# A change to a kernel

A Trainium2 kernel in raw Bass. Each change is traced through the code before it is run; then its result is given, and at the end why.

## The kernel

This version passes the check below. Parts that the changes do not touch are left out, as marked.

~~~python
import math
from contextlib import ExitStack
import numpy as np
import concourse.bass as bass
from concourse import mybir
F32 = mybir.dt.float32
F32R = mybir.dt.float32r
I32 = mybir.dt.int32
I8 = mybir.dt.int8
U32 = mybir.dt.uint32
ALU = mybir.AluOpType
ACT = mybir.ActivationFunctionType
X = mybir.AxisListType.X
ds = bass.ds
P = 128
B, T, C = 4, 512, 512
H, N = 32, 16
Q = 64
NCH = T // Q
G = C // P
TT = T // P
NT = B * TT
E = 4
# ... lines 24 to 32 left out
SHRINKS = np.linspace(0.4, 1.0, 16).astype(np.float32)[10:]
NS = len(SHRINKS)
# ... lines 35 to 40 stand in the diff
    pass
def bc(ap, *shape):
    return ap.to_broadcast([P, *shape])
def allocate(nc, ctx):
    k = Shared()
    def sb(name, shape, dt=F32):
        return ctx.enter_context(nc.sbuf_tensor(name, [P, *shape], dt))
# ... lines 48 to 57 left out
    k.W = [ctx.enter_context(nc.psum_tensor(f"work{i}", [P, 512], F32)) for i in range(4)]
    k.A = [ctx.enter_context(nc.psum_tensor(f"scores{i}", [P, 512], F32)) for i in range(4)]
    def dram(name, shape, dt=F32):
        return nc.dram_tensor(name, shape, dt).ap()
    k.rkvg = dram("rkvg", [4, B, G, P, T])
# ... lines 63 to 65 left out
    k.fc_deq = dram("fc_deq", [HID, C])
    k.proj_deq = dram("proj_deq", [C, HID])
    return k
def allocate_time_mix(nc, ctx, k):
    def sb(name, shape, dt=F32):
        return ctx.enter_context(nc.sbuf_tensor(name, [P, *shape], dt))
    k.wb = sb("wb", [G, Q])
    k.wkv = sb("wkv", [H, N])
# ... lines 74 to 79 stand in the diff
    def __init__(self, nc, ctx):
        def sem(kind):
            return ctx.enter_context(nc.semaphore("q_" + kind))
        self.w_loaded0, self.w_loaded1, self.stored, self.consts = sem("w_loaded0"), sem("w_loaded1"), sem("stored"), sem("consts")
        self.base_step, self.scaled, self.a_ready, self.t_ready = sem("base_step"), sem("scaled"), sem("a_ready"), sem("t_ready")
        self.d_ready, self.sq_ready, self.err_ready = sem("d_ready"), sem("sq_ready"), sem("err_ready")
# ... lines 86 to 98 stand in the diff
        self.d = [sb(f"d{i}", [qb, BLK]) for i in range(2)]
        if y_of is None:
            self.y = sb("y", [qb, BLK])
        self.err, self.cand = sb("err", [NS, qb]), sb("cand", [NS, qb])
        self.base = [sb(f"base{i}", [qb]) for i in range(2)]
        self.rbase = [sb(f"rbase{i}", [qb]) for i in range(2)]
        self.amax, self.least, self.pick = sb("amax", [qb]), sb("least", [qb]), sb("pick", [qb])
        self.scale, self.rscale = sb("scale", [qb]), sb("rscale", [qb])
    def signals(self, s):
        self.w_loaded0, self.w_loaded1, self.stored, self.consts = s.w_loaded0, s.w_loaded1, s.stored, s.consts
# ... lines 109 to 113 left out
    def magnitudes(self, j):
# ... lines 115 to 128 left out
    def store(self, sp, dst, n):
        sp.wait_ge(self.deq_ready, n + 1 + self.DEQ)
        sp.dma_start(dst, self.out(n).rearrange("p b e -> p (b e)")).then_inc(self.stored, 16)
# ... lines 132 to 169 left out
    def round_clip(self, dve, n):
        v = self.nc.vector
        dve.wait_ge(self.y_ready, n + 1 + self.Y)
        v.tensor_scalar(self.out(n), self.out(n), float(QMAX), -float(QMAX), ALU.min, ALU.max).then_inc(self.rounded, 1)
        dve.wait_ge(self.rounded, 2 * n + 1)
        v.tensor_scalar(self.out(n), self.out(n), MAGIC, MAGIC, ALU.add, ALU.subtract).then_inc(self.rounded, 1)
# ... lines 176 to 192 left out
    def to_base(self, pool, n, j):
# ... lines 194 to 196 left out
        self.nc.gpsimd.tensor_tensor(self.magnitudes(j), self.w[j][:], bc(self.rbase[j][:].unsqueeze(2), self.blocks, BLK), ALU.mult).then_inc(self.scaled, 1)
    def to_grid(self, pool, n, j):
        pool.wait_ge(self.pick_step, 6 * n + 6 + self.PICK)
        if self.y_of is None:
            pool.wait_ge(self.stored, 16 * n + self.STORED)
        self.nc.gpsimd.tensor_tensor(self.out(n), self.w[j][:], bc(self.rscale[:].unsqueeze(2), self.blocks, BLK), ALU.mult).then_inc(self.y_ready, 1)
    def from_grid(self, pool, n):
        pool.wait_ge(self.rounded, 2 * n + 2)
        self.nc.gpsimd.tensor_tensor(self.out(n), self.out(n), bc(self.scale[:].unsqueeze(2), self.blocks, BLK), ALU.mult).then_inc(self.deq_ready, 1)
PROJ_NEXT = [("q_base", 2), ("ln",), ("tr",), ("xt",), ("xx",), ("mix", 4), ("mix", 5), ("q_mag", 2)]
PROJ_FIRST = [("ln",), ("tr",), ("xt",), ("xx",), ("weights",), ("mix", 4), ("mix", 5), ("q_base", 2), ("q_mag", 2)]
PROJ_STEPS = [
    ("proj", 0), ("q_shrink", 0, 0), ("mix", 2), ("q_shrink", 0, 1), ("evac", 0, 0), ("q_shrink", 0, 2), ("proj", 1), ("mix", 3),
    ("evac", 0, 1), ("q_shrink", 0, 3), ("ln",), ("evac", 1, 0), ("q_shrink", 0, 4),
    ("evac", 1, 1), ("q_shrink", 0, 5), ("tr",), ("proj", 2), ("xt",), ("q_base", 1), ("q_pick", 0), ("q_grid", 0),
    ("q_mag", 1), ("xx",), ("mix", 4), ("q_round", 0), ("q_shrink", 1, 0), ("evac", 2, 0), ("q_deq", 0), ("proj", 3),
    ("q_shrink", 1, 1), ("evac", 2, 1), ("q_shrink", 1, 2), ("mix", 5), ("evac", 3, 0), ("q_shrink", 1, 3),
# ... lines 214 to 229 stand in the diff
        head_of, lam_of = sb("head_of", [8]), sb("lam_of", [G, 8])
        tok = sb("tok", [P], I32, p=NT)
# ... lines 232 to 234 left out
        onehot, prefix, slot_e = sb("onehot", [E, NT]), sb("prefix", [E, NT]), sb("slot_e", [E, NT])
        ones16 = sb("ones16", [NT])
        counts = sb("counts", [2, E])
# ... lines 238 to 273 stand in the diff
                sp.wait_ge(xT_filled, 4 * b + 4)
                sp.dma_start(xt[:], x_v[ds(b, 1)].rearrange("o p t c -> p (o t) c")).then_inc(x_loaded, 16)
            def load_w(i):
                sp.dma_start(w_nat[i][:], weights[i].rearrange("(g p) i -> p g i", p=P)).then_inc(w_in[i], 16)
            def load_tile(b, j):
                q.load(sp, w_v[ds(2 * b + j, 1)].rearrange("o p x -> p (o x)"), 2 * b + j, j)
            def zero_rows(b):
                sp.dma_start(sorted_v[ds(b, 1)].rearrange("o p t d -> p (o t) d"),
                             zeros[:].unsqueeze(1).to_broadcast([P, SLOT_TILES // B, C])).then_inc(zeroed, 16)
            def store(b, m):
# ... lines 284 to 290 stand in the diff
                store(b, 0)
                store(b, 1)
                if more:
                    load_tile(b + 1, 0)
# ... lines 295 to 304 stand in the diff
                load_w(i)
            load_tile(0, 0)
            load_tile(0, 1)
            load_w(4)
            sp.dma_start(k.bo[:], a["bo"].partition_broadcast(P)).then_inc(bo_in, 16)
            sp.wait_ge(zeros_ready, 1)
# ... lines 311 to 319 stand in the diff
        def _(pool):
# ... lines 321 to 355 left out
            g.memset(xT[:, :, 0:1], 0.0).then_inc(xT_zero, 1)
# ... lines 357 to 364 stand in the diff
                        q.to_base(pool, 2 * b + arg[0], arg[0] % 2)
                    elif step == "q_grid":
                        q.to_grid(pool, 2 * b + arg[0], arg[0])
                    elif step == "q_deq":
# ... lines 369 to 374 left out
        def _(act):
            s = nc.scalar
            def weight_copies(lo, hi):
                for u in range(lo, hi):
                    w, ic = divmod(u, G)
                    dst = wo if w == 4 else wt[w]
                    act.wait_ge(wt_filled, u + 1)
                    s.activation(dst[:, ic, :], k.W[u % 4][:], ACT.Copy).then_inc(wt_done, 1)
            def steps(b, script):
                for step, *arg in script:
# ... lines 385 to 388 left out
                    elif step == "ln":
                        act.wait_ge(stat_step, 9 * b + 9 + 9)
                        s.activation(std[:], mv[:, :, 1], ACT.Sqrt, bias=k.eps[:, 0:1]).then_inc(std_ready, 1)
                    elif step == "xt":
                        for ic in range(G):
                            act.wait_ge(xT_filled, 4 * b + 4 + ic + 1 + 4)
                            act.wait_ge(mixed, 16 * b + 16 + 16)
# ... lines 396 to 407 stand in the diff
            act.dma_start(lam_all[:], a["time_decay"].partition_broadcast(P)).then_inc(heads_in, 16)
            act.dma_start(u_all[:], a["time_faaaa"].partition_broadcast(P)).then_inc(heads_in, 16)
            act.sem_inc(proj_filled, 16)
            act.sem_inc(proj_done, 8)
# ... lines 412 to 422 left out
                s.activation(k.wm[:, hp, :], dpos[:], ACT.Exp, scale=lam_pair[:, hp:hp + 1]).then_inc(tables, 1)
# ... lines 424 to 430 stand in the diff
            done = [0]
# ... lines 432 to 536 left out
        def _(pe):
            t = nc.tensor
            def weight_transposes(lo, hi):
                for u in range(lo, hi):
                    w, ic = divmod(u, G)
                    if ic == 0:
                        pe.wait_ge(w_in[w], 16)
                    if u >= 4:
                        pe.wait_ge(wt_done, u - 3)
                    for oc in range(G):
                        if w == 2:
                            m = t.matmul(k.W[u % 4][:, P * oc:P * oc + P], w_nat[w][:, oc, P * ic:P * ic + P],
                                         centre[:], start=True, stop=True)
                        else:
                            m = t.transpose(k.W[u % 4][:, P * oc:P * oc + P], w_nat[w][:, oc, P * ic:P * ic + P], k.ident[:])
                    m.then_inc(wt_filled, 1)
            def steps(b, script):
                for step, *arg in script:
                    if step == "tr":
                        pe.wait_ge(xn_ready, 4 * b + 4 + 4)
                        for ic in range(G):
                            if not (isinstance(b, int) and b < 0):
                                pe.wait_ge(proj_done, 16 * b + 4 + ic + 1 + 8)
                            for tt in range(TT):
                                m = t.transpose(k.A[ic][:, P * tt:P * tt + P], xt[:, tt, P * ic:P * ic + P], k.ident[:])
                            m.then_inc(xT_filled, 1)
                    elif step == "weights":
# ... lines 564 to 569 stand in the diff
                        banks = (k.W, k.A)[m % 2]
                        for oc in range(G):
                            pe.wait_ge(proj_done, 16 * b + 4 * m - 8 + oc + 1 + 8)
                            if m == 3 and not (isinstance(b, int) and b == B - 1):
                                pe.wait_ge(xT_ready, 4 * b + 4 + oc + 1)
# ... lines 575 to 577 left out
                            mm.then_inc(proj_filled, 1)
            pe.sem_inc(xT_filled, 4)
            pe.wait_ge(const_step, N_CONST)
            pe.wait_ge(eid_ready, 1)
            t.transpose(k.W[2][:, 0:NT], eid_row[:], k.ident[0:NT, 0:NT]).then_inc(small_mm, 1)
            pe.wait_ge(vecs_in, 16 * 10)
            t.transpose(k.W[3][:, 0:10 * G], vecs[:], k.ident[0:10 * G, 0:10 * G]).then_inc(small_mm, 1)
            pe.wait_ge(tot_ready, 1)
            t.matmul(k.W[1][:, 0:E], tri[:], tiles[:], start=True, stop=True).then_inc(small_mm, 1)
            t.matmul(k.W[1][:, E:2 * E], ones[:], tiles[:], start=True, stop=True).then_inc(small_mm, 1)
            pe.wait_ge(cols_ready, 1)
            t.matmul(k.W[0][:, 0:G], centre[:], k.cols[:, BV, :], start=True, stop=True).then_inc(small_mm, 1)
            steps(-1, PROJ_FIRST)
            pe.wait_ge(wt_done, WO)
# ... lines 592 to 600 stand in the diff
        ahead = word.endswith("+")
        name = word.rstrip("+")
        kind = name.rstrip("0123456789_")
# ... lines 604 to 614 stand in the diff
    sqr1_1 ysq2 kbd1+ vbd1+ pos1_3 sqr1_2 ysq3 turn0 grstd2 turn1 pos1_4 turn2 grstd3 turn3 mag0+ sqr1_3 turn4 sqr1_4 pos1_5
    vn0+ kbd2+ sqr1_5 pos0_0+ pos0_1+ uT0+ sqr0_0+ vn1+ pos0_2+ sqr0_1+ kbd3+ pos0_3+ vbd2+ pos0_4+ rstd turn5 turn6 turn7
# ... lines 617 to 623 stand in the diff
    err0_5+ zn0+ gated0+ sums0_4+ kn3+ sums0_5+ attm3_0+ pick0+
""")
PE_ORDER = order("""
    sc3 vT3 var1 u3 y2 kT0+ y3 turn0 var2 sc0+ var3 turn1 turn2 turn3 turn4 vT0+ sc1+ wo0 u0+ vT1+ wo1 wo2 kT1+ wo3 turn5
# ... lines 628 to 638 stand in the diff
            return ctx.enter_context(nc.semaphore("at_" + name))
        rkv, gate = two("u_rkv", [3, T]), two("u_gate", [T])
        rw = two("rw", [T])
        def part(zone, i, n):
            return zone[:, n * i:n * i + n]
        rm = [part(zone_hi, i, 4 * T).rearrange("p (j c t) -> p j c t", j=4, c=NCH) for i in range(2)]
        attm = [part(zone_hi, 2 + i, 4 * T).rearrange("p (c j t) -> p c j t", c=NCH, j=4) for i in range(2)]
        kbd = [part(zone_lo, i, 2 * T).rearrange("p (c a t) -> p c a t", c=NCH, a=2) for i in range(2)]
# ... lines 647 to 659 stand in the diff
        kn_filled, kn_ready, vn_filled, vn_ready = sem("kn_filled"), sem("kn_ready"), sem("vn_filled"), sem("vn_ready")
        u_filled, u_ready, scanned = sem("u_filled"), sem("u_ready"), sem("scanned")
        y_filled, yc_ready, sq_ready, var_filled, gvar_ln, grstd = sem("y_filled"), sem("yc_ready"), sem("sq_ready"), sem("var_filled"), sem("gvar_ln"), sem("grstd")
        zn_ready, gated = sem("zn_ready"), sem("gated")
        wo_filled, x_loaded, xb_ready, x1_ready, x1_stored = sem("wo_filled"), sem("x_loaded"), sem("xb_ready"), sem("x1_ready"), sem("x1_stored")
        stat_step, var_ln, rstd_ready, h_ready, slots_now = sem("stat_step"), sem("var_ln"), sem("rstd_ready"), sem("h_ready"), sem("slots_now")
        turned, at_hi_ready, at_lo_ready = sem("turned"), sem("at_hi_ready"), sem("at_lo_ready")
        rows_left = sem("rows_left")
        x_v = a["x"].rearrange("b (t p) c -> b p t c", p=P)
        x1_v = k.x1.rearrange("(b t p) c -> b p t c", b=B, p=P)
# ... lines 670 to 676 stand in the diff
        def at_place(t, u):
# ... lines 678 to 682 left out
        def bank_of(kind, g, x=0):
            return k.W[ring[(kind, g, x)] % 4]
        def program(eng, script, step):
            for kind, i, ahead in script:
                if ahead:
                    step(-1, 0, kind, i)
            with eng.Fori(0, B - 1) as b:
                for kind, i, ahead in script:
                    step(b, b + 1 if ahead else b, kind, i)
# ... lines 692 to 722 stand in the diff
                    done(sp, x1_stored, 16 * b)
                    sp.sem_inc(passed, 1)
                    sp.dma_start(xb[:], x_v[ds(b, 1)].rearrange("o p t c -> p (o t) c")).then_inc(x_loaded, 16)
                elif kind == "st_x":
                    done(sp, x1_ready, 4 * b + 4)
# ... lines 728 to 734 stand in the diff
                sp.dma_start(raw(4 * i, 4), fc_v[i]).then_inc(fc_in[i], 16)
            done(sp, x1_stored, 16 * B)
            sp.wait_ge(q.stored, 16 * 4 * B + q.STORED)
        @block.gpsimd
        def _(pool):
            g_ = nc.gpsimd
            def step(body, b, kind, i):
                g = i[0] if i else 0
                U, p = 4 * b + g, g % 2
                n = N0 + 2 * b + g
                if kind == "rw":
                    pool.wait_ge(loaded[p], 48 * (2 * b + g // 2 + 1))
                    done(pool, y_filled, U - 1)
                    g_.tensor_tensor(rw[p][:].rearrange("p (c t) -> p c t", t=Q), rkv[p][:, 0, :].rearrange("p (c t) -> p c t", t=Q),
                                     bc(k.wb[:, g:g + 1, :], NCH, Q), ALU.mult).then_inc(rw_ready, 1)
                elif kind == "tobase":
                    q.to_base(pool, n, i[0])
                elif kind == "grid":
                    q.to_grid(pool, n, i[0])
                elif kind == "deq":
                    q.from_grid(pool, n)
                elif kind == "xbias":
                    pool.wait_ge(x_loaded, 16 * b + 16)
                    g_.tensor_tensor(xb[:], xb[:], k.bo[:].unsqueeze(1).to_broadcast([P, TT, C]), ALU.add).then_inc(xb_ready, 1)
                elif kind == "scat":
                    g_.tensor_copy(slot_now[:], k.slot[:, ds(4 * b, 4)]).then_inc(slots_now, 1)
                    pool.wait_ge(slots_now, 5 * b + 1)
                    for t in range(TT):
                        done(pool, h_ready, 4 * b + t + 1)
                        if t:
                            pool.wait_ge(slots_now, 5 * b + t + 1)
# ... lines 766 to 771 stand in the diff
            pool.sem_inc(rows_left, EARLIER)
            pool.sem_inc(rw_ready, EARLIER)
            program(pool, POOL_ORDER, step)
        @block.scalar
        def _(act):
            s = nc.scalar
            for x in (kbd_ready, vbd_ready, vn_ready, u_ready, yc_ready, sq_ready, gvar_ln, grstd):
                act.sem_inc(x, EARLIER)
            s.preload_act_table_set("natural_log_exp_and_others")
            def step(body, b, kind, i):
# ... lines 782 to 784 left out
                if kind == "turn":
                    if last(body):
# ... lines 787 to 789 left out
                        s.activation(at_place(at_hi, u), four(k.A[u % 4]), ACT.Copy).then_inc(at_hi_ready, 1)
# ... lines 791 to 820 left out
                elif kind == "ysq":
                    done(act, y_filled, U + 1)
                    done(act, gated, U - 1)
                    s.activation(yc[p][:], bank_of("y", g)[:], ACT.Copy).then_inc(yc_ready, 1)
                    done(act, var_filled, U)
                    s.activation(sq[:], bank_of("y", g)[:], ACT.Square).then_inc(sq_ready, 1)
                elif kind == "grstd":
                    done(act, var_filled, U + 1)
                    done(act, zn_ready, U)
                    s.activation(grstd_t[:], bank_of("var", g)[:], ACT.Ln, bias=k.eps[:, 1:2]).then_inc(gvar_ln, 1)
                    done(act, gvar_ln, U + 1)
                    s.activation(grstd_t[:], grstd_t[:], ACT.Exp, scale=-0.5).then_inc(grstd, 1)
                elif kind == "rstd":
                    act.wait_ge(stat_step, 9 * b + 9)
                    s.activation(ln_var[:], mv[:, :, 1], ACT.Ln, bias=k.eps[:, 0:1]).then_inc(var_ln, 1)
                    act.wait_ge(var_ln, b + 1)
                    done(act, h_ready, 4 * b)
                    s.activation(rstd[:], ln_var[:], ACT.Exp, scale=-0.5).then_inc(rstd_ready, 1)
            program(act, ACT_ORDER, step)
# ... lines 840 to 847 stand in the diff
                g = i[0] if i else 0
                U, p = 4 * b + g, g % 2
                n = N0 + 2 * b + g
                if kind == "turn":
                    if last(body):
                        u = i[0]
# ... lines 854 to 859 stand in the diff
                    q.difference(dve, n, g, i[1])
# ... lines 861 to 901 left out
                    v.tensor_tensor(xb[:, t, :], bank_of("wo", 0, t)[:], xb[:, t, :], ALU.add).then_inc(x1_ready, 1)
# ... lines 903 to 917 left out
        def _(pe):
# ... lines 919 to 925 left out
            def bank(body, kind, g, x=0):
                at = ring[(kind, g, x)]
# ... lines 928 to 940 left out
            def step(body, b, kind, i):
# ... lines 942 to 991 left out
                elif kind == "var":
                    w = bank(body, "var", g)
                    done(pe, sq_ready, U + 1)
                    t_.matmul(w[:], k.j16[:], sq[:], start=True, stop=True).then_inc(var_filled, 1)
                elif kind == "turn":
                    if last(body):
                        u = i[0]
                        pe.wait_ge(raw_in, 16 * E)
# ... lines 1000 to 1006 left out
                elif kind == "wo":
                    t = i[0]
                    done(pe, gated, 4 * b + 4)
                    w = bank(body, "wo", 0, t)
                    tok = slice(P * t, P * t + P)
# ... lines 1012 to 1017 stand in the diff
    for kind, i, ahead in PE_ORDER:
        if kind in ("kT", "vT"):
            uses += [({"kT": "kn", "vT": "vn"}[kind], i[0], x, ahead) for x in range(2)]
        elif kind in ("u", "y", "var"):
            uses.append((kind, i[0], 0, ahead))
        elif kind == "wo":
            uses.append((kind, 0, i[0], ahead))
    assert len(uses) % 4 == 0
    return uses
# ... lines 1027 to 1033 stand in the diff
""")
SEARCH_ACT = order("""
    gap mag pos0 gap pos1 gap sqr0 pos2 gap sqr1 pos3 gap sqr2 pos4 gap sqr3 pos5 gap sqr4 gap sqr5
""")
def search_steps(script, gap):
    out = []
    for n in reversed(range(B)):
        at = SEARCH_PERIOD * n
        for kind, i, _ in script:
# ... lines 1043 to 1047 left out
def experts(nc, k, at_hi, at_lo, fc_hi, fc_lo, raw, raw_t, w_proj, signals, fc_in, pj_in, scattered):
    ctx = ExitStack()
    with ctx:
        def two(name, shape, dt=F32):
            return [ctx.enter_context(nc.sbuf_tensor(f"{name}{i}", [P, *shape], dt)) for i in range(2)]
        def sem(name):
            return ctx.enter_context(nc.semaphore("ex_" + name))
        N0 = 4 * B
        hn, gu, yo = two("ex_h", [C]), two("ex_gu", [C]), two("ex_y", [C])
        hh, hl, gh, gl = two("ex_hT_hi", [4, P], F32R), two("ex_hT_lo", [4, P], F32R), two("ex_guT_hi", [4, P], F32R), two("ex_guT_lo", [4, P], F32R)
        loaded, stored = [sem(f"loaded{i}") for i in range(2)], [sem(f"stored{i}") for i in range(2)]
        fc_filled, fc_hi_ready, fc_lo_ready = sem("fc_filled"), sem("fc_hi_ready"), sem("fc_lo_ready")
# ... lines 1060 to 1066 stand in the diff
        early_banks = [k.A[3], k.A[2], k.A[1], k.A[0], k.W[3], k.W[2]]
        h_v = k.h_sorted.rearrange("(t p) d -> t p d", p=P)
# ... lines 1069 to 1077 left out
        block = ctx.enter_context(nc.Block())
        @block.sync
        def _(sp):
# ... lines 1081 to 1084 left out
            sp.wait_ge(scattered, 64 * B)
# ... lines 1086 to 1109 left out
        def _(pool):
# ... lines 1111 to 1118 left out
        def _(pe):
# ... lines 1120 to 1172 left out
        def _(act):
# ... lines 1174 to 1185 left out
            def search(gap):
# ... lines 1187 to 1218 left out
        def _(dve):
# ... lines 1220 to 1228 left out
            def search(gap):
# ... lines 1230 to 1257 left out
FT = FB // P
NBLK = B * T // FB
LAG = 2
def ffn(nc, k, out, fc_hi, fc_lo, pj_hi, pj_lo, raw_t, raw_at, pj_in):
    ctx = ExitStack()
    with ctx:
        def sb(name, shape, dt=F32):
            return ctx.enter_context(nc.sbuf_tensor("ff_" + name, [P, *shape], dt))
        def sem(name):
            return ctx.enter_context(nc.semaphore("ff_" + name))
        xs = [sb(f"x{i}", [FT, C]) for i in range(2)]
        yg = sb("y", [FT, C])
        place = [raw_at]
        def late(name, shape, dt=F32):
            at = place[0]
# ... lines 1273 to 1278 left out
        stats, mv, std, rstd, pause = sb("stats", [FT, 6]), sb("mv", [FT, 2]), sb("std", [FT]), sb("rstd", [FT]), sb("pause", [1])
        x_in, x_out, y_in = [sem(f"x_in{i}") for i in range(2)], [sem(f"x_out{i}") for i in range(2)], sem("y_in")
# ... lines 1281 to 1294 left out
        block = ctx.enter_context(nc.Block())
        @block.sync
        def _(sp):
# ... lines 1298 to 1309 left out
        def _(pool):
# ... lines 1311 to 1318 left out
        def _(act):
# ... lines 1320 to 1354 left out
        def _(dve):
# ... lines 1356 to 1419 left out
        def _(pe):
# ... lines 1421 to 1428 left out
            def proj(g):
# ... lines 1430 to 1481 left out
def decoder_block(nc, a, out):
    with ExitStack() as ctx:
        k = allocate(nc, ctx)
# ... lines 1485 to 1508 stand in the diff
                experts(nc, k, at_hi, at_lo, fc_hi, fc_lo, raw, raw_t, a["w_proj"], signals, fc_in, pj_in, scattered)
            pj_hi, pj_lo = (part.enter_context(nc.sbuf_tensor(n, [P, HC, C], F32R)) for n in ("pj_hi", "pj_lo"))
            ffn(nc, k, out, fc_hi, fc_lo, pj_hi, pj_lo, raw_t, raw_at, pj_in)
_NAMES = {"x": "x", "tok": "itok_BxS_13_99985", "ctx": "ctx_2048", "w_fc": "L0_ffn_w_fc", "w_proj": "L0_ffn_w_proj"}
# ... lines 1513 to 1528 left out
~~~

## The check

Each version is built for the chip and then run in the instruction-level simulator with its race detector on. The run must end, and the outputs must be finite and agree with the reference within bounds. A version can fail by a data race, a semaphore race, a deadlock, NaN or inf, wrong values, a read of memory that it has not written, or a refusal by the build. The simulator fills memory that was never written with NaN and refuses most reads of bytes that still belong to an earlier tile.

## Change 1, to the kernel above

~~~diff
--- before.py
+++ after.py
@@ -35,6 +35,7 @@
 QW = 1024
 ROW_AT = 640
 ROW_EX = HID - 2 * ROW_AT
+RAW_BYTES = 16 * 512 * 4
 TINY = 1e-8
 BIG_LAM = 1e30
 class Shared:
@@ -74,6 +75,14 @@
     k.wm = sb("wm", [H // 2, Q])
     k.scan_w = sb("scan_w", [G, 32, NCH - 1])
     k.bo = sb("bo_rows", [C])
+class Area:
+    def __init__(self, nc, at, size):
+        self.nc, self.at, self.end = nc, at, at + size
+    def place(self, name, shape, dt=F32, p=P):
+        t = self.nc.alloc_sbuf_tensor_at(name, [p, *shape], dt, offset=self.at)
+        self.at += math.prod(shape) * (1 if dt == I8 else 4)
+        assert self.at <= self.end, name
+        return t
 VEC_NAMES = ["br", "bk", "bv", "bg", "ln_g", "ln_b", "maa_r", "maa_k", "maa_v", "maa_g"]
 BR, BK, BV, BG, LNG, LNB, MAA = 0, 1, 2, 3, 4, 5, 6
 class QuantSignals:
@@ -86,13 +95,13 @@
         self.pick_step, self.y_ready, self.rounded, self.deq_ready = sem("pick_step"), sem("y_ready"), sem("rounded"), sem("deq_ready")
 class Quant:
     D, ERR, Y, DEQ, PICK, STORED = 2, 2, 2, 1, 12, 16
-    def __init__(self, nc, ctx, k, signals, name, width, magnitudes=2, y_of=None):
+    def __init__(self, nc, place, k, signals, name, width, magnitudes=2, y_of=None):
         self.signals(signals)
         self.nc, self.shrink, self.top, self.off = nc, k.shrink, k.top, k.off
         self.blocks = qb = width // BLK
         self.y_of = y_of
         def sb(kind, shape, dt=F32):
-            return ctx.enter_context(nc.sbuf_tensor(f"{name}_{kind}", [P, *shape], dt))
+            return place(f"{name}_{kind}", shape, dt)
         self.w = [sb(f"w{i}", [qb, BLK]) for i in range(2)]
         self.a = [sb(f"a{i}", [qb, BLK]) for i in range(magnitudes)]
         self.t = [sb(f"t{i}", [qb, BLK], I8) for i in range(2)]
@@ -214,16 +223,33 @@
     ("evac", 3, 1), ("q_shrink", 1, 4), ("q_base", 2), ("q_shrink", 1, 5), ("q_mag", 2), ("q_pick", 1),
     ("q_grid", 1), ("q_round", 1), ("q_deq", 1),
 ]
-PROJ_LAST = [x for x in PROJ_STEPS if x not in PROJ_NEXT]
-def front(nc, k, q, a, wt, wo):
-    ctx = ExitStack()
-    with ctx:
-        def sb(name, shape, dt=F32, p=P):
-            return ctx.enter_context(nc.sbuf_tensor(name, [p, *shape], dt))
+PROJ_LAST = [x for x in PROJ_STEPS if x not in PROJ_NEXT and x not in (("q_round", 1), ("q_deq", 1))]
+PROJ_LAST.insert(PROJ_LAST.index(("evac", 1, 1)) + 1, ("wo",))
+LAST_TILE = 2 * B - 1
+WT_BYTES, X_BYTES, SETUP_BYTES, KEEP_BYTES = 4 * G * C * 4, 24592, 21568, 10592
+TM_BYTES = WT_BYTES + X_BYTES + SETUP_BYTES + KEEP_BYTES
+def front(nc, ctx, block, k, q, a, wo, zone_at, tm_at, first_loads, proj_done, mixed, out_stored, blank, wt_done):
+    if True:
         def sem(name):
             return ctx.enter_context(nc.semaphore(name))
+        zone = Area(nc, zone_at, 2 * RAW_BYTES)
+        projected = Area(nc, tm_at, WT_BYTES)
+        rows = Area(nc, tm_at + WT_BYTES, X_BYTES)
+        setup = Area(nc, tm_at + WT_BYTES + X_BYTES, SETUP_BYTES)
+        keep = Area(nc, tm_at + WT_BYTES + X_BYTES + SETUP_BYTES, KEEP_BYTES)
+        sb = setup.place
         weights = [a["Wr"], a["Wk"], a["Wv"], a["Wg"], a["Wo"]]
-        w_nat = [sb(f"w_nat{i}", [G, C]) for i in range(5)]
+        wt = [projected.place(f"wt{m}", [G, C]) for m in range(4)]
+        w_nat, xm = [None] * 5, [None] * 4
+        for i in (2, 3):
+            w_nat[i] = zone.place(f"w_nat{i}", [G, C])
+        for i in (2, 3):
+            xm[i] = zone.place(f"xm{i}", [G, T])
+        for i in (0, 1):
+            w_nat[i] = zone.place(f"w_nat{i}", [G, C])
+        for i in (0, 1):
+            xm[i] = zone.place(f"xm{i}", [G, T])
+        w_nat[4] = sb("w_nat4", [G, C])
         vecs = sb("vecs", [P], p=10 * G)
         lam_all, u_all = sb("lam_all", [H]), sb("u_all", [H])
         lam_ch, lam_pair, u_pair = sb("lam_ch", [G]), sb("lam_pair", [H // 2]), sb("u_pair", [H // 2])
@@ -238,36 +264,31 @@
         over, tiles = sb("over", [E, NT]), sb("tiles", [E])
         first, off = sb("first", [E]), sb("off", [E])
         slot_f, exp_c, exp_f = sb("slot_f", [NT]), sb("exp_c", [SLOT_TILES, E - 1]), sb("exp_f", [SLOT_TILES])
-        centre, tri, ones, zeros = sb("centre", [P]), sb("tri", [P]), sb("ones", [P]), sb("zeros", [C])
+        centre, tri, ones, zeros = sb("centre", [P]), sb("tri", [P]), sb("ones", [P]), keep.place("zeros", [C])
         t_row, diff, rev = sb("t_row", [Q]), sb("diff", [Q]), sb("rev", [1])
         k128, tile_no = sb("k128", [NT]), sb("tile_no", [SLOT_TILES])
         dpos, dgt, deq0 = sb("dpos", [Q]), sb("dgt", [Q]), sb("deq0", [Q])
         not_first = sb("not_first", [32, NCH - 1])
         w_q, wkv_h, diag_u = sb("w_q", [G]), sb("wkv_h", [H]), sb("diag_u", [H // 2, Q])
-        xt = sb("x_in", [TT, C])
-        stats, mv, std, rstd = sb("stats", [TT, 6]), sb("mv", [TT, 2]), sb("std", [TT]), sb("rstd", [TT])
-        pause = sb("pause", [1])
-        xT = sb("xT", [G, T + 1])
-        xx = sb("xx", [G, T])
-        xm = [sb(f"xm{i}", [G, T]) for i in range(4)]
-        out = [sb(f"proj_out{i}", [T]) for i in range(2)]
+        xt, xT, xx = rows.place("x_in", [TT, C]), rows.place("xT", [G, T + 1]), rows.place("xx", [G, T])
+        out = [keep.place(f"proj_out{i}", [T]) for i in range(G)]
+        stats, mv, std, rstd = (keep.place(n, s) for n, s in (("stats", [TT, 6]), ("mv", [TT, 2]), ("std", [TT]), ("rstd", [TT])))
+        pause = keep.place("pause", [1])
         vecs_in, heads_in, routed_in, bo_in = sem("vecs_in"), sem("heads_in"), sem("routed_in"), sem("bo_in")
         w_in = [sem(f"w_in{i}") for i in range(5)]
         zeros_ready, zeroed, const_step, dve_step = sem("zeros_ready"), sem("zeroed"), sem("const_step"), sem("dve_step")
-        wt_filled, wt_done = sem("wt_filled"), sem("wt_done")
+        wt_filled = sem("wt_filled")
         small_mm, lam_exp, tables, lam_ready, eid_ready = sem("small_mm"), sem("lam_exp"), sem("tables"), sem("lam_ready"), sem("eid_ready")
         cols_ready, tot_ready, small_read = sem("cols_ready"), sem("tot_ready"), sem("small_read")
         x_loaded, stat_step, std_ready, rstd_ready, xn_ready = sem("x_loaded"), sem("stat_step"), sem("std_ready"), sem("rstd_ready"), sem("xn_ready")
         xT_filled, xT_ready, xx_ready, xT_zero = sem("xT_filled"), sem("xT_ready"), sem("xx_ready"), sem("xT_zero")
-        mixed, proj_filled, proj_done = sem("mixed"), sem("proj_filled"), sem("proj_done")
-        out_stored = [sem(f"out_stored{i}") for i in range(2)]
+        proj_filled = sem("proj_filled")
         x_v = a["x"].rearrange("b (t p) c -> b p t c", p=P)
         w_v = a["w_fc"].rearrange("(n p r) i -> n p (r i)", p=P, r=2)
         deq_v = k.fc_deq.rearrange("(n p r) i -> n p (r i)", p=P, r=2)
         sorted_v = k.h_sorted.rearrange("(n t p) d -> n p t d", n=B, p=P)
         N_CONST = 21
         WO = 4 * G
-        block = ctx.enter_context(nc.Block())
         @block.sync
         def _(sp):
             def load_x(b):
@@ -284,7 +305,7 @@
                 for oc in range(G):
                     sp.wait_ge(proj_done, 16 * b + 4 * m + oc + 1 + 8)
                     dst = k.rkvg[m, ds(b, 1), oc].rearrange("o p t -> p (o t)")
-                    sp.dma_start(dst, out[oc % 2][:]).then_inc(out_stored[oc % 2], 16)
+                    sp.dma_start(dst, out[oc][:]).then_inc(out_stored[oc], 16)
             def batch(b, more):
                 if more:
                     load_x(b + 1)
@@ -295,10 +316,12 @@
                 store(b, 2)
                 zero_rows(b)
                 q.store(sp, deq_v[ds(2 * b, 1)].rearrange("o p x -> p (o x)"), 2 * b)
+                if not more:
+                    first_loads(sp)
                 store(b, 3)
                 if more:
                     load_tile(b + 1, 1)
-                q.store(sp, deq_v[ds(2 * b + 1, 1)].rearrange("o p x -> p (o x)"), 2 * b + 1)
+                    q.store(sp, deq_v[ds(2 * b + 1, 1)].rearrange("o p x -> p (o x)"), 2 * b + 1)
             sp.dma_start(tok[:], a["tok"].rearrange("b (i p) -> (b i) p", p=P)).then_inc(routed_in, 16)
             load_x(0)
             for i in range(4):
@@ -311,9 +334,8 @@
             with sp.Fori(0, B - 1) as b:
                 batch(b, True)
             batch(B - 1, False)
-            for i in range(2):
-                sp.wait_ge(out_stored[i], 16 * (8 * B + 1))
-            sp.wait_ge(q.stored, 16 * 2 * B + q.STORED)
+            for i in range(G):
+                sp.wait_ge(out_stored[i], 16 * (4 * B + 1))
             sp.wait_ge(bo_in, 16)
             sp.wait_ge(zeroed, 16 * B)
         @block.gpsimd
@@ -357,8 +379,11 @@
             q.constants(pool)
             q.init(pool)
             g.memset(zeros[:], 0.0).then_inc(zeros_ready, 1)
+            for i in range(G):
+                pool.sem_inc(out_stored[i], 16)
+            pool.wait_ge(wt_done, WO)
             for i in range(2):
-                pool.sem_inc(out_stored[i], 16)
+                g.memset(w_nat[i][:], 0.0).then_inc(blank, 1)
             def steps(b, script):
                 for step, *arg in script:
                     if step == "q_base":
@@ -396,12 +421,14 @@
                             s.activation(xT[:, ic, 1:T + 1], k.A[ic][:], ACT.Copy).then_inc(xT_ready, 1)
                     elif step == "weights":
                         weight_copies(0, WO)
+                    elif step == "wo":
+                        weight_copies(WO, 5 * G)
                     elif step == "evac":
                         m, half = arg
                         for oc in (2 * half, 2 * half + 1):
                             act.wait_ge(proj_filled, 16 * b + 4 * m + oc + 1 + 16)
-                            act.wait_ge(out_stored[oc % 2], 16 * (8 * b + 2 * m + oc // 2 + 1))
-                            s.activation(out[oc % 2][:], (k.W, k.A)[m % 2][oc][:], ACT.Silu if m == 3 else ACT.Identity,
+                            act.wait_ge(out_stored[oc], 16 * (4 * b + m + 1))
+                            s.activation(out[oc][:], (k.W, k.A)[m % 2][oc][:], ACT.Silu if m == 3 else ACT.Identity,
                                          bias=k.bv_c[:, oc:oc + 1] if m == 2 else k.cols[:, m, oc:oc + 1]).then_inc(proj_done, 1)
             for i, name in enumerate(VEC_NAMES):
                 act.dma_start(vecs[G * i:G * i + G, :], a[name].rearrange("(g p) -> g p", p=P)).then_inc(vecs_in, 16)
@@ -424,7 +451,6 @@
             with act.Fori(0, B - 1) as b:
                 steps(b, PROJ_STEPS)
             steps(B - 1, PROJ_LAST)
-            weight_copies(WO, 5 * G)
         @block.vector
         def _(dve):
             v = nc.vector
@@ -564,6 +590,11 @@
                         pe.wait_ge(cols_ready, 1)
                         pe.wait_ge(small_read, 1)
                         weight_transposes(0, WO)
+                    elif step == "wo":
+                        for i in range(G):
+                            pe.wait_ge(proj_done, 16 * b + i + 1 + 8)
+                        weight_transposes(WO, 5 * G)
+                        pe.wait_ge(wt_done, 5 * G)
                     elif step == "proj":
                         m = arg[0]
                         pe.wait_ge(mixed, 16 * b + 4 * m + 4 + 16)
@@ -592,9 +623,6 @@
             with pe.Fori(0, B - 1) as b:
                 steps(b, PROJ_STEPS)
             steps(B - 1, PROJ_LAST)
-            for i in range(G):
-                pe.wait_ge(proj_done, 16 * (B - 1) + 8 + i + 1 + 8)
-            weight_transposes(WO, 5 * G)
 def order(text):
     steps = []
     for word in text.split():
@@ -604,11 +632,11 @@
         steps.append((kind, [int(x) for x in name[len(kind):].split("_") if x], int(ahead)))
     return steps
 SP_ORDER = order("""
-    ld_rm3 ld_rkv0+ ld_x ld_rkv1+ ld_c ld_rm0+ ld_g2 ld_t0+ ld_g3 ld_rm1+ ld_rkv2+ st_t0 ld_g0+ ld_g1+ ld_rkv3+ ld_rm2+
+    ld_rm3 ld_rkv0+ ld_x ld_rkv1+ ld_c ld_rm0+ ld_g2 ld_t0+ tail+ ld_g3 ld_rm1+ ld_rkv2+ st_t0 ld_g0+ ld_g1+ ld_rkv3+ ld_rm2+
     ld_t1+ st_x st_t1
 """)
 POOL_ORDER = order("""
-    rw0+ tobase0+ rw1+ grid1 deq1 rw2+ tobase1+ scat left rw3+ xbias+ grid0+ deq0+
+    rw0+ tail+ tobase0+ rw1+ grid1 deq1 rw2+ tobase1+ scat left rw3+ xbias+ grid0+ deq0+
 """)
 ACT_ORDER = order("""
     uT1 pos0_5 sqr0_3 vn2 mag1 vbd3 uT2 kbd0+ grstd0 sqr0_4 vbd0+ pos1_0 sqr0_5 pos1_1 ysq1 vn3 uT3 grstd1 sqr1_0 pos1_2
@@ -617,7 +645,7 @@
     turn8 turn9 turn10 turn11 turn12 turn13 turn14 turn15 sqr0_2+ ysq0+
 """)
 DVE_ORDER = order("""
-    err1_0 attm3_1 scan3 err1_1 sums1_0 zn1 err1_2 round0 gated1 base0+ sums1_1 kn0+ sums1_2 attm0_0+ zn2 err1_3 attm0_1+
+    err1_0 attm3_1 scan3 err1_1 sums1_0 zn1 err1_2 round0 gated1 base0+ sums1_1 kn0+ tail+ sums1_2 attm0_0+ zn2 err1_3 attm0_1+
     gated2 zn3 gated3 turn0 err1_4 turn1 attm1_0+ sums1_3 turn2 sums1_4 turn3 err1_5 turn4 res0 sums1_5 err0_0+ err0_1+
     scan0+ pick1 sums0_0+ res1 res2 round1 kn1+ sums0_1+ res3 err0_2+ err0_3+ moments kn2+ base1+ sums0_2+ attm1_1+ h turn5
     turn6 turn7 turn8 turn9 turn10 turn11 turn12 turn13 turn14 turn15 attm2_0+ scan1+ attm2_1+ err0_4+ sums0_3+ scan2+
@@ -628,11 +656,16 @@
     turn6 turn7 turn8 turn9 turn10 turn11 turn12 turn13 turn14 turn15 kT2+ u1+ y0+ vT2+ sc2+ u2+ var0+ kT3+ y1+
 """)
 EARLIER = 64
-def attention(nc, k, q, a, wo, raw, raw_in, zone_hi, zone_lo, at_hi, at_lo, fc_in, scattered):
+def time_mix(nc, k, signals, a, wo, raw, raw_at, raw_in, zone_hi, zone_lo, zone_at, tm_at, at_hi, at_lo, fc_in, scattered):
     ctx = ExitStack()
     with ctx:
-        def sb(name, shape, dt=F32):
-            return ctx.enter_context(nc.sbuf_tensor(name, [P, *shape], dt))
+        late = Area(nc, tm_at, WT_BYTES)
+        search = Area(nc, tm_at + WT_BYTES, X_BYTES)
+        early = Area(nc, tm_at + WT_BYTES + X_BYTES, SETUP_BYTES)
+        small = Area(nc, tm_at + TM_BYTES - 188, 188)
+        q_front = Quant(nc, Area(nc, raw_at, RAW_BYTES).place, k, signals, "q", QW)
+        q = Quant(nc, search.place, k, signals, "p", ROW_AT)
+        sb = early.place
         def two(name, shape, dt=F32):
             return [sb(f"{name}{i}", shape, dt) for i in range(2)]
         def sem(name):
@@ -647,13 +680,12 @@
         vbd = [part(zone_lo, 2 + i, 2 * T).rearrange("p (c a t) -> p c a t", c=NCH, a=2) for i in range(2)]
         kn = [part(zone_lo, 4 + i, 2 * T).rearrange("p (c n) -> p c n", c=NCH) for i in range(2)]
         vn = [part(zone_lo, 6 + i, 2 * T).rearrange("p (c n) -> p c n", c=NCH) for i in range(2)]
-        uT, ssc = sb("uT", [32, NCH - 1]), two("ssc", [32, NCH - 1])
-        yc, sq, grstd_t = two("yc", [T]), sb("sq", [T]), sb("grstd_t", [T])
-        yg = sb("yg", [G, T])
-        xb, h = sb("xb", [TT, C]), sb("h_rows", [TT, C])
-        stats, mv, ln_var, rstd = sb("stats2", [TT, 6]), sb("mv2", [TT, 2]), sb("ln_var2", [TT]), sb("rstd2", [TT])
-        slot_now = sb("slot_now", [TT], U32)
-        pause, pause_p = sb("pause2", [1]), sb("pause_p", [1])
+        uT, *ssc = (search.place(n, [32, NCH - 1]) for n in ("uT", "ssc0", "ssc1"))
+        *yc, sq, grstd_t = (late.place(n, [T]) for n in ("yc0", "yc1", "sq", "grstd_t"))
+        yg, xb, h = (late.place(n, [TT, C]) for n in ("yg", "xb", "h_rows"))
+        stats, mv, ln_var, rstd = (small.place(n, s) for n, s in (("stats2", [TT, 6]), ("mv2", [TT, 2]), ("ln_var2", [TT]), ("rstd2", [TT])))
+        slot_now = small.place("slot_now", [TT], U32)
+        pause, pause_p = small.place("pause2", [1]), small.place("pause_p", [1])
         loaded, gate_in = [sem(f"loaded{i}") for i in range(2)], [sem(f"gate_in{i}") for i in range(2)]
         rm_loaded, blank, passed = [sem(f"rm_loaded{i}") for i in range(2)], sem("blank"), sem("passed")
         kbd_ready, vbd_ready, rw_ready, scores_filled, attm_ready = sem("kbd_ready"), sem("vbd_ready"), sem("rw_ready"), sem("scores_filled"), sem("attm_ready")
@@ -670,7 +702,10 @@
         w_v = a["w_proj"].rearrange("(i p) x -> i p x", p=P)
         deq_v = k.proj_deq.rearrange("(i p) x -> i p x", p=P)
         fc_v = k.fc_deq.rearrange("(i u p) d -> i p u d", u=4, p=P)
+        fc_rows = k.fc_deq.rearrange("(n p r) i -> n p (r i)", p=P, r=2)
         N0 = 2 * B
+        proj_done, mixed, wt_done = sem("proj_done"), sem("mixed"), sem("wt_done")
+        out_stored = [sem(f"out_stored{i}") for i in range(G)]
         block = ctx.enter_context(nc.Block())
         def last(body):
             return isinstance(body, int) and body == B - 1
@@ -692,31 +727,53 @@
             for kind, i, ahead in script:
                 if not ahead:
                     step(B - 1, B - 1, kind, i)
+        def load_unit(sp, b, g):
+            for m in (1, 2, 0):
+                sp.dma_start(rkv[g % 2][:, m, :], k.rkvg[m, ds(b, 1), g].rearrange("o p t -> p (o t)")).then_inc(loaded[g % 2], 16)
+        def load_blocks(sp, b, g):
+            for j in range(4):
+                sp.dma_start(rm[g % 2][32 * j:32 * j + 32, j].rearrange("p c t -> p (c t)"),
+                             k.rkvg[0, ds(b, 1), g, 32 * j:32 * j + 32].rearrange("o p t -> p (o t)")).then_inc(rm_loaded[g % 2], 16)
+        def load_gate(sp, b, g):
+            sp.dma_start(gate[g % 2][:], k.rkvg[3, ds(b, 1), g].rearrange("o p t -> p (o t)")).then_inc(gate_in[g % 2], 16)
+        def first_loads(sp):
+            for i in range(G):
+                sp.wait_ge(out_stored[i], 16 * (4 + 1))
+            load_unit(sp, 0, 0)
+            load_unit(sp, 0, 1)
+            sp.wait_ge(blank, 2)
+            for g in range(2):
+                load_blocks(sp, 0, g)
+                load_gate(sp, 0, g)
+        front(nc, ctx, block, k, q_front, a, wo, zone_at, tm_at, first_loads, proj_done, mixed, out_stored, blank, wt_done)
         @block.sync
         def _(sp):
-            def step(_, b, kind, i):
+            def step(body, b, kind, i):
                 g = i[0] if i else 0
                 U, p = 4 * b + g, g % 2
+                if isinstance(body, int) and body < 0 and kind in ("ld_rkv", "ld_rm", "ld_g") and g < 2:
+                    return
                 if kind == "ld_rkv":
                     done(sp, kbd_ready, 2 * U - 2)
                     done(sp, vbd_ready, 2 * U - 2)
                     sp.sem_inc(passed, 1)
                     done(sp, rw_ready, U - 1)
-                    for m in (1, 2, 0):
-                        sp.dma_start(rkv[p][:, m, :], k.rkvg[m, ds(b, 1), g].rearrange("o p t -> p (o t)")).then_inc(loaded[p], 16)
+                    load_unit(sp, b, g)
                 elif kind == "ld_rm":
                     done(sp, scores_filled, 4 * U - 4)
-                    for j in range(4):
-                        sp.dma_start(rm[p][32 * j:32 * j + 32, j].rearrange("p c t -> p (c t)"),
-                                     k.rkvg[0, ds(b, 1), g, 32 * j:32 * j + 32].rearrange("o p t -> p (o t)")).then_inc(rm_loaded[p], 16)
+                    load_blocks(sp, b, g)
                 elif kind == "ld_g":
                     done(sp, gated, U - 1)
-                    sp.dma_start(gate[p][:], k.rkvg[3, ds(b, 1), g].rearrange("o p t -> p (o t)")).then_inc(gate_in[p], 16)
+                    load_gate(sp, b, g)
                 elif kind == "ld_t":
                     q.load(sp, w_v[ds(b, 1), :, ROW_AT * g:ROW_AT * g + ROW_AT].rearrange("o p x -> p (o x)"), N0 + 2 * b + g, g)
+                elif kind == "tail":
+                    if isinstance(body, int) and body < 0:
+                        q_front.store(sp, fc_rows[LAST_TILE], LAST_TILE)
                 elif kind == "st_t":
                     q.store(sp, deq_v[ds(b, 1), :, ROW_AT * g:ROW_AT * g + ROW_AT].rearrange("o p x -> p (o x)"), N0 + 2 * b + g)
                 elif kind == "ld_c":
+                    sp.wait_ge(q.stored, 16 * N0 + q.STORED)
                     sp.dma_start(raw(4 * b, 4), a["ctx"][ds(b, 1)].rearrange("o (f p) d -> p (o f) d", p=P)).then_inc(raw_in, 16)
                 elif kind == "ld_x":
                     done(sp, h_ready, 4 * b)
@@ -728,7 +785,8 @@
                     sp.sem_inc(passed, 1)
                     sp.dma_start(x1_v[ds(b, 1)].rearrange("o p t c -> p (o t) c"), xb[:]).then_inc(x1_stored, 16)
             sp.sem_inc(x1_stored, EARLIER)
-            sp.wait_ge(blank, 2)
+            sp.wait_ge(mixed, 16 * B + 16)
+            sp.wait_ge(proj_done, 16 * B + 8)
             program(sp, SP_ORDER, step)
             for i in range(4):
                 sp.wait_ge(turned, 4 * i + 4)
@@ -766,6 +824,9 @@
                         g_.tensor_tensor(pause_p[:], k.eps[:, 0:1], k.eps[:, 0:1], ALU.mult).then_inc(slots_now, 1)
                         g_.indirect_dma_start(k.h_sorted[:, :], bass.IndirectOffsetOnAxis(slot_now[:, t:t + 1], 0),
                                               h[:, t, :], None).then_inc(scattered, 16)
+                elif kind == "tail":
+                    if isinstance(body, int) and body < 0:
+                        q_front.from_grid(pool, LAST_TILE)
                 elif kind == "left" and not last(body):
                     pool.wait_ge(scattered, 64 * b + 64)
                     pool.sem_inc(rows_left, 1)
@@ -840,8 +901,6 @@
         @block.vector
         def _(dve):
             v = nc.vector
-            for x in rm:
-                v.memset(x[:], 0.0).then_inc(blank, 1)
             for x in (kn_ready, attm_ready, scanned, zn_ready, gated, x1_ready, h_ready):
                 dve.sem_inc(x, EARLIER)
             def step(body, b, kind, i):
@@ -854,6 +913,9 @@
                         done(dve, y_filled, 4 * B)
                         dve.wait_ge(at_hi_ready, u + 1)
                         v.tensor_tensor(at_place(at_lo, u), four(k.A[u % 4]), at_place(at_hi, u).bitcast(F32), ALU.subtract).then_inc(at_lo_ready, 1)
+                elif kind == "tail":
+                    if isinstance(body, int) and body < 0:
+                        q_front.round_clip(dve, LAST_TILE)
                 elif kind == "base":
                     q.base_scale(dve, n, g, B + b + 1)
                 elif kind == "err":
@@ -1012,6 +1074,7 @@
                     for g in range(G):
                         m = t_.matmul(w[:], yg[:, g, tok], wo[:, g, :], start=(g == 0), stop=(g == G - 1))
                     m.then_inc(wo_filled, 1)
+            pe.wait_ge(proj_done, 16 * B + 8)
             program(pe, PE_ORDER, step)
 def work_bank_uses():
     uses = []
@@ -1027,7 +1090,6 @@
 bank_uses = work_bank_uses()
 ring = {u[:3]: i for i, u in enumerate(bank_uses)}
 USED_TILES = NT + E - 1
-RAW_BYTES = 16 * 512 * 4
 SEARCH_PERIOD = 8
 SEARCH_DVE = order("""
     base0 gap gap err0 gap err1 gap sums0 err2 gap sums1 err3 gap sums2 err4 gap sums3 err5 gap sums4 gap sums5 pick gap gap round
@@ -1060,7 +1122,9 @@
         hT_filled, hT_hi, hT_lo, p_filled, silu_ready, gu_ready = sem("hT_filled"), sem("hT_hi"), sem("hT_lo"), sem("p_filled"), sem("silu_ready"), sem("gu_ready")
         guT_filled, guT_hi, guT_lo, y_filled, y_ready = sem("guT_filled"), sem("guT_hi"), sem("guT_lo"), sem("y_filled"), sem("y_ready")
         hT_bank, p_bank, guT_bank, y_bank, fc_bank = k.W[0:2], k.W[2:4], k.A[0:2], k.A[2], k.A[3]
-        q = Quant(nc, ctx, k, signals, "e", ROW_EX, 1,
+        def sb(name, shape, dt=F32):
+            return ctx.enter_context(nc.sbuf_tensor(name, [P, *shape], dt))
+        q = Quant(nc, sb, k, signals, "e", ROW_EX, 1,
                   lambda n: raw_t[:, 4 * (n - N0):4 * (n - N0) + 4].rearrange("p u x -> p (u x)")[:, 2 * ROW_AT:].rearrange("p (b e) -> p b e", e=BLK))
         w_v = w_proj.rearrange("(i p) x -> i p x", p=P)
         EARLY = 6
@@ -1485,24 +1549,21 @@
         raw_in = ctx.enter_context(nc.semaphore("raw_in"))
         fc_in, pj_in = ([ctx.enter_context(nc.semaphore(f"{n}{i}")) for i in range(4)] for n in ("fc_in", "pj_in"))
         scattered = ctx.enter_context(nc.semaphore("scattered"))
+        raw_t = ctx.enter_context(nc.sbuf_tensor("raw", [P, 16, 512], F32, side="right"))
+        raw_at = nc.sbuf_top
+        zone = ExitStack()
+        zone_hi, zone_lo = (zone.enter_context(nc.sbuf_tensor(n, [P, 16 * 512], F32, side="right")) for n in ("zone_hi", "zone_lo"))
+        zone_at = nc.sbuf_top
+        at_hi, at_lo = (nc.alloc_sbuf_tensor_at(n, [P, 4 * E, 512], F32R, offset=raw_at - (i + 1) * RAW_BYTES)
+                        for i, n in enumerate(("at_hi", "at_lo")))
+        signals = QuantSignals(nc, ctx)
+        def raw(n, count):
+            return raw_t[:, n:n + count] if isinstance(n, int) else raw_t[:, ds(n, count)]
         with ExitStack() as part:
-            signals = QuantSignals(nc, ctx)
             allocate_time_mix(nc, part, k)
             wo = part.enter_context(nc.sbuf_tensor("wo", [P, G, C], F32))
-            with ExitStack() as proj:
-                q = Quant(nc, proj, k, signals, "q", QW)
-                wt = [proj.enter_context(nc.sbuf_tensor(f"wt{m}", [P, G, C], F32)) for m in range(4)]
-                front(nc, k, q, a, wt, wo)
-            raw_t = ctx.enter_context(nc.sbuf_tensor("raw", [P, 16, 512], F32, side="right"))
-            raw_at = nc.sbuf_top
-            zone = ExitStack()
-            zone_hi, zone_lo = (zone.enter_context(nc.sbuf_tensor(n, [P, 16 * 512], F32, side="right")) for n in ("zone_hi", "zone_lo"))
-            at_hi, at_lo = (nc.alloc_sbuf_tensor_at(n, [P, 4 * E, 512], F32R, offset=raw_at - (i + 1) * RAW_BYTES)
-                            for i, n in enumerate(("at_hi", "at_lo")))
-            def raw(n, count):
-                return raw_t[:, n:n + count] if isinstance(n, int) else raw_t[:, ds(n, count)]
-            q = Quant(nc, part, k, signals, "p", ROW_AT)
-            attention(nc, k, q, a, wo, raw, raw_in, zone_hi, zone_lo, at_hi, at_lo, fc_in, scattered)
+            part.enter_context(nc.sbuf_tensor("time_mix_area", [P, TM_BYTES // 4], F32, side="right"))
+            time_mix(nc, k, signals, a, wo, raw, raw_at, raw_in, zone_hi, zone_lo, zone_at, nc.sbuf_top, at_hi, at_lo, fc_in, scattered)
         with ExitStack() as part:
             fc_hi, fc_lo = (part.enter_context(nc.sbuf_tensor(n, [P, 4, HID], F32R)) for n in ("fc_hi", "fc_lo"))
             with zone:
~~~

### Trace

1. Hunks in order.
 - `RAW_BYTES` moves up; `Area` places tensors at fixed offsets; `Quant` takes a `place` function.
 - `PROJ_LAST` loses `("q_round", 1)` and `("q_deq", 1)` and gains `("wo",)` after `("evac", 1, 1)`.
 - `front` shares the block of `time_mix`. Its buffers lie in `zone`, `projected`, `rows`, `setup` and `keep`. `out` grows to 4 buffers with 4 `out_stored` semaphores.
 - SP: `first_loads` goes before the last `store(b, 3)`, and the last tile's store becomes conditional. Pool: increments for 4 `out_stored`, then memsets of `w_nat[0..1]` on `blank` after `wt_done >= WO`.
 - ACT and PE: the Wo transposes become a script step.
 - Orders gain `tail+`. `time_mix` overlays `late`, `search`, `early`, `small`; `q_front` lies at `raw_at`.
 - SP waits on `mixed` and `proj_done`, PE on `proj_done`. DVE loses the `rm` memsets.
 - `decoder_block` allocates raw, zones and the area up front.

2. Zone layout. Each `[G, C]` tensor is 4*512*4 = 8192 bytes and `RAW_BYTES` is 32768. The order is w_nat2, w_nat3, xm2, xm3 (first 32768), then w_nat0, w_nat1, xm0, xm1. The right-side stack places `zone_hi` first and `zone_lo` below it, so `zone_at` is the start of `zone_lo`. Thus `zone_lo` holds w_nat2, w_nat3, xm2, xm3, and `zone_hi` holds w_nat0, w_nat1, xm0, xm1. `rm[i] = part(zone_hi, i, 4*T)` is 8192 bytes, so rm0 = w_nat0 and rm1 = w_nat1. The memsets of `w_nat[i]` therefore zero the bytes of `rm`. `attm` covers xm0 and xm1.

3. Is w_nat0 or w_nat1 still read when Pool clears it? `pool.wait_ge(wt_done, WO)` requires 16 ACT copies, each after `wt_filled`, so the transposes have completed. Only weights 0 to 3 are involved, and w_nat4 lies in `setup`. This closes.

4. `first_loads` waits. `out_stored[i] >= 16*(4+1)` means the Pool increment of 16 plus four stores, all of batch 0. That covers m = 0..3 of batch 0. A store of one oc always follows the previous one through `evac`, so the counts are ordered. `load_unit(sp, 0, 0)` and `load_unit(sp, 0, 1)` write `rkv[0]` and `rkv[1]`, in `early` (setup). Setup holds `vecs`, `centre`, `diag_u`, `w_nat4` and so on.

5. Does `early` overlap w_nat4 while it is being read? w_nat4 sits first in `setup` after the four others go to `zone`: bytes 0..8191. `rkv` is `two("u_rkv", [3, T])`: 6144 bytes each, 0..12287, exactly over w_nat4. `first_loads` runs after `store(b, 2)` and the tile store in `batch(B - 1, False)`. `store(b, 2)` waits `proj_done >= 16*3 + 8 + oc + 1 + 8`, for m = 2 of the last batch. PE's `wo` step stands after `evac 1 1` and before proj 2. It ends with `pe.wait_ge(wt_done, 5 * G)`. So proj 2 is issued only after all Wo copies, and m = 2 completion implies the transposes have finished. Does the race detector see the chain? wt_done (ACT) → PE → proj_filled → ACT → proj_done → SP. This closes.

6. The other `setup` bytes under `rkv`, `gate` and `rw`: `vecs`, `lam_all`, one-hot tables, `centre`. Sizes of `early`: 12288 + gate 4096 + rw 4096 = 20480 of 21568. Readers of these other setup bytes run before `PROJ_STEPS`, but in Pool, DVE, ACT and PE prologues. `centre` is last read by PE weight 2 transposes, before projections. The ACT `tables` activations precede ACT's `PROJ_STEPS`, so they complete before later semaphores on ACT by queue FIFO plus later increments. DVE table work precedes the mixing of `PROJ_STEPS`, and `mixed` reaches SP through PE. Pool's prologue precedes its `wt_done` wait and quantiser steps; SP has passed `q.store`, which waits `deq_ready`. All are engine-FIFO predecessors of a signal SP has waited for. `first_loads` comes after these. Routing reads of setup on DVE have their own `dve_step` signals; the lines are left out.

7. ACT's prologue memory includes `k.wm` via `dpos`, read at tables time. The same reasoning applies.

8. `wo` bank use. `weight_transposes(WO, 5*G)` has u = 16..19, bank `k.W[u % 4]` = W0..W3. In `PROJ_LAST` this comes after `evac 1 1`. `proj 0` wrote `k.W`, evacuated by `evac 0 *`. PE waits `proj_done >= 16*b + i + 1 + 8`, which reaches m = 0's four evacuations. `wt_done >= u - 3` = 13..16 also holds. Then proj 2 writes `k.W` for m = 2, after `wt_done >= 20`. ACT order: `evac 1 1` then `wo` then later `evac 2 0`, so ACT copies u = 16..19 as PE fills. PE order: proj 0, proj 1, `wo`, proj 2. No cycle.

9. Is `("evac", 1, 1)` present in `PROJ_LAST` for PE? One list serves all engines, so yes. PE ignores `evac`. `w_in[4]` is awaited in `weight_transposes` when ic == 0. Closed.

10. `PROJ_LAST` filter: `("q_base", 2)`, `("q_mag", 2)`, `ln`, `tr`, `xt`, `xx`, `mix 4`, `mix 5` and the two tile steps are dropped. `q_grid 1` remains. So `to_grid` for tile 7 runs, while round, deq and store are the `tail` steps: DVE `round_clip(dve, 7)`, Pool `from_grid(pool, 7)`, SP `store(.., 7)`. `LAST_TILE = 2*B - 1 = 7`, matching 2b+1 at b = 3.

11. Order of shared quantiser counters. Next tile is N0 = 8. DVE order: `err..`, `base0+`, `kn0+`, `tail+`. In the -1 body, DVE does base0 (tile 8) then kn0 then tail. Pool: rw0, tail, tobase0. `base_scale` for tile 8 writes `q.base[0]`, in `search`, not `q_front`. `scale` and `rscale` of `q_front` are separate. DVE's kn0 needs ACT/PE output, not Pool. Pool rw0 needs `loaded[0] >= 48`, already issued. Pool tail waits `rounded >= 2*7 + 2 = 16`, from DVE tail. SP: ld_rkv0 skipped, `ld_rkv1` skipped, rm0 and g skipped, `ld_t0+`, then `tail+`. `ld_t0` has waits in `load` which may count `stored` or `scaled` for tile N0; those lines are left out.

12. Could `ld_t0+` (tile 8) wait on tile 6 or 7 finishing the grid? `to_grid` for tile 7 ran in front. If the wait covers tile 6 only, it holds. The DVE base0 step waits for tile 8's load, which SP issues before `tail`. No cycle appears.

13. `stored` counter. `to_grid` for tile 8 waits `stored >= 16*8 + 16`, meaning 8 stores; the tail store supplies the eighth. Pool's grid0+ follows tail. `ld_c` now waits `16*N0 + q.STORED` = 144 before writing `raw`, which shares bytes with `q_front`. That closes the raw overlay. Are `q_front`'s other readers finished? The deq of tile 7 follows round, pick and search.

14. Overlay of `search` on `rows` (xt, xT, xx). `ld_t0+` writes `p_w0` there. SP first waits `mixed >= 16*B + 16 = 80`. `mixed` preload is 16, four mixes of four per batch: 80 is all mixes, so xx and xT reads finished. `xt` was read by transposes before. This closes the rows; `uT` and `ssc` sit in `search` after the quantiser.

15. Overlay of `late` (yc, sq, yg, xb) on `wt`. SP's `proj_done >= 16*B + 8 = 72` protects xb loads; 16 evacuations per batch plus 8 gives 72. ACT's ysq0+ depends on y_filled, which PE issues after `pe.wait_ge(proj_done, 72)`. DVE and Pool writes to late follow those.

16. Overlay of `zone_lo` (kbd, vbd, kn, vn) on w_nat2, w_nat3, xm2, xm3. kn0/kn1 = `part(zone_lo, 4..5, 2T)`, bytes 16384..24575 = xm2; vn is xm3. kbd, vbd are w_nat2/3, free early. kn0 writes come after PE's `kn_filled`, and PE has waited 72, so xm2/3 reads are complete. Who zeroes kbd? kbd blocks are written by ACT or Pool in left-out lines; before this change only `rm` was memset.

17. `attm` on xm0, xm1: attm0_0+ follows scores from PE, after the 72 wait. `load_blocks` to rm0, rm1 waits `blank >= 2`. The order closes.

18. ACT early steps: kbd0+ comes first. In the -1 body kbd0+ reads `rkv[0]`, writes w_nat2. Fine, since proj weights are done by ACT order.

19. `small` at `tm_at + TM_BYTES - 188`: stats2 96 + mv2 32 + ln_var2 16 + rstd2 16 + slot_now 16 + pauses 8 = 184, within 188. Keep: zeros 2048 + four outs 8192 = 10240, + stats 96 + mv 32 + std 16 + rstd 16 + pause 4 = 10404; 10592 - 188 = 10404. No overlap.

20. Rows: xt 8192 + xT 4*513*4 = 8208 + xx 8192 = 24592, exact. The `search` Quant with width 640: w, a, t, d, y: 5120 + 5120 + 1280 + 5120 + 2560 = 19200, plus err and cand 2*6*qb*4 and small; qb depends on unseen BLK. uT and ssc add 3*32*7*4 = 2688. That totals 21888, leaving 2704: with BLK 32, qb = 20, err/cand 960 and nine vectors 720 fit. The `q_front` Quant is 1.6 times: 30720 + 2688 = 33408 if qb = 32.

21. Does that exceed `RAW_BYTES` 32768? Width 1024: w 8192, a 8192, t 2048, d 8192, y 4096 = 30720. err and cand are 2*NS*qb*4 = 48*qb, and the nine vectors 36*qb. 84*qb must be at most 2048, so qb <= 24. The assertion depends on BLK, left out. With BLK = 64, qb = 16 gives 1344, total 32064, which fits; width 640 gives qb = 10. BLK = 32 would fail. Width `ROW_EX` = HID - 1280 must be a multiple too. Some of the deliberate sizes elsewhere are exact to the byte, which suggests BLK of 64 or more; it is not printed.

22. Total SBUF: raw 32768 + zones 65536 + area 8192*4 + 24592 + 21568 + 10592 = 89520 gives 187824. Left side: wo 8192, wkv 32*16*4 = 2048, wm 4096, scan_w 3584, bo 2048, wb 1024 = 20992, total 208816, plus the common tensors of `allocate` (left out). The limit is about 208 KiB, leaving about 4,000. The common tensors printed in use include `ident` 512 and `j16` 512, plus `cols`, `shrink` and slots, each small. It probably fits.

23. PE's first attention banks: after 72, all banks are evacuated. ACT's `preload_act_table_set` is only scheduling. Pool's `rw0+` in -1 writes `rw` in `early`, after loaded.

24. Forecast. The order of every traced overlay closes; the riskiest access is `load_unit` over w_nat4, closed by `pe.wait_ge(wt_done, 5 * G)` before proj 2. Remaining risk lies in the unprinted block size and the space margin, and in setup readers on left-out lines. A pass is forecast.

Verdict before the run: it passes the check (chance of passing: 66 in 100).

### Result

The version was refused by the build.

~~~text
AssertionError: SBUF tensor p_cand_81 offset=93712 not aligned to 32
  line 667, in time_mix: q = Quant(nc, search.place, k, signals, "p", ROW_AT)
  line 111, in __init__: self.err, self.cand = sb("err", [NS, qb]), sb("cand", [NS, qb])
  line 104, in sb: return place(f"{name}_{kind}", shape, dt)
  line 82, in place: t = self.nc.alloc_sbuf_tensor_at(name, [p, *shape], dt, offset=self.at)
~~~

## Why change 1 failed

Another version passed the same check. Against the failing version:

~~~diff
--- before.py
+++ after.py
@@ -80,7 +80,7 @@
         self.nc, self.at, self.end = nc, at, at + size
     def place(self, name, shape, dt=F32, p=P):
         t = self.nc.alloc_sbuf_tensor_at(name, [p, *shape], dt, offset=self.at)
-        self.at += math.prod(shape) * (1 if dt == I8 else 4)
+        self.at += -(-math.prod(shape) * (1 if dt == I8 else 4) // 32) * 32
         assert self.at <= self.end, name
         return t
 VEC_NAMES = ["br", "bk", "bv", "bg", "ln_g", "ln_b", "maa_r", "maa_k", "maa_v", "maa_g"]
@@ -226,9 +226,9 @@
 PROJ_LAST = [x for x in PROJ_STEPS if x not in PROJ_NEXT and x not in (("q_round", 1), ("q_deq", 1))]
 PROJ_LAST.insert(PROJ_LAST.index(("evac", 1, 1)) + 1, ("wo",))
 LAST_TILE = 2 * B - 1
-WT_BYTES, X_BYTES, SETUP_BYTES, KEEP_BYTES = 4 * G * C * 4, 24592, 21568, 10592
+WT_BYTES, X_BYTES, SETUP_BYTES, KEEP_BYTES = 4 * G * C * 4, 24608, 22016, 10752
 TM_BYTES = WT_BYTES + X_BYTES + SETUP_BYTES + KEEP_BYTES
-def front(nc, ctx, block, k, q, a, wo, zone_at, tm_at, first_loads, proj_done, mixed, out_stored, blank, wt_done):
+def front(nc, ctx, block, k, q, a, wo, zone_at, tm_at, first_loads, proj_done, mixed, out_stored, blocks, blank, wt_done):
     if True:
         def sem(name):
             return ctx.enter_context(nc.semaphore(name))
@@ -382,8 +382,8 @@
             for i in range(G):
                 pool.sem_inc(out_stored[i], 16)
             pool.wait_ge(wt_done, WO)
-            for i in range(2):
-                g.memset(w_nat[i][:], 0.0).then_inc(blank, 1)
+            for x in blocks:
+                g.memset(x[:], 0.0).then_inc(blank, 1)
             def steps(b, script):
                 for step, *arg in script:
                     if step == "q_base":
@@ -662,7 +662,7 @@
         late = Area(nc, tm_at, WT_BYTES)
         search = Area(nc, tm_at + WT_BYTES, X_BYTES)
         early = Area(nc, tm_at + WT_BYTES + X_BYTES, SETUP_BYTES)
-        small = Area(nc, tm_at + TM_BYTES - 188, 188)
+        small = Area(nc, tm_at + TM_BYTES - 288, 288)
         q_front = Quant(nc, Area(nc, raw_at, RAW_BYTES).place, k, signals, "q", QW)
         q = Quant(nc, search.place, k, signals, "p", ROW_AT)
         sb = early.place
@@ -745,7 +745,7 @@
             for g in range(2):
                 load_blocks(sp, 0, g)
                 load_gate(sp, 0, g)
-        front(nc, ctx, block, k, q_front, a, wo, zone_at, tm_at, first_loads, proj_done, mixed, out_stored, blank, wt_done)
+        front(nc, ctx, block, k, q_front, a, wo, zone_at, tm_at, first_loads, proj_done, mixed, out_stored, rm, blank, wt_done)
         @block.sync
         def _(sp):
             def step(body, b, kind, i):
~~~

The message gives the rule: an SBUF tensor's offset must be a multiple of 32. `Area.place` passes `offset=self.at`, then advances it by the raw size, `self.at += math.prod(shape) * (1 if dt == I8 else 4)`.

`search` begins at a multiple of 32. The Quant tensors before `err` take 19200 bytes, a multiple of 32. `err` is `[NS, qb]` with `NS` = 6, so 24*qb bytes. The reported 93712 is 16 past a multiple of 32, which fits qb = 10: 240 bytes from 93472. `cand` therefore starts misaligned. `q_front`, placed first, fits with qb = 16: `err` takes 384 bytes.

Others would follow (not run): `xT` takes 4*513*4 = 8208 bytes, leaving `xx` off by 16; `X_BYTES` 24592 shifts `early` by 16; `small` starts 188 bytes before the end.

The repair rounds each advance up to 32, and sets `X_BYTES` to 24608, `SETUP_BYTES` to 22016, `KEEP_BYTES` to 10752 and `small` to 288 bytes, all multiples of 32. That cures the placement. The passing kernel took these tensors from `nc.sbuf_tensor` without hand-made offsets.

On a chip. The build refuses this version, so no program exists and nothing reaches a chip.

The trace in hindsight. Steps 19 to 21 went wrong. They added up sizes and asked only whether each area was full, never where each tensor starts. Step 20 wrote "Rows: xt 8192 + xT 4*513*4 = 8208 + xx 8192 = 24592, exact" and took exactness as soundness, though 8208 is 16 past a multiple of 32. Step 19 found the small tensors packed in 184 of 188 bytes, with 16-byte ones among them, and closed on "No overlap". Step 21 even formed qb = 10 without computing the 240-byte `err` that sets the next offset.

The assumption was that `alloc_sbuf_tensor_at` accepts any byte offset that fits. The printed sum `X_BYTES` = 24592 showed that `rows` and `setup` could not both start on a multiple of 32, whatever `tm_at` is. Element alignment, the rule the Trainium skill's SBUF page states, is met by 93712; the builder's 32-byte rule is stricter and comes from the message.

To carry over. When a change replaces allocator-placed SBUF tensors with hand-computed offsets, work out each tensor's start modulo 32 as well as the area total. Sizes such as 8208, 240 or 16 bytes leave the next start misaligned unless the cursor is rounded up.
